# A change to a kernel

A Trainium2 kernel in Tile for eight cores. Each change is traced through the code before it is run; then its result is given, and at the end why.

## The reference

~~~python
import numpy as np
import jax
import jax.numpy as jnp
def _softmax(x, axis=-1):
    return jax.nn.softmax(x, axis=axis)
def _gelu(x):
    return jax.nn.gelu(x, approximate=True)
def _silu(x):
    return jax.nn.silu(x)
def _sigmoid(x):
    return jax.nn.sigmoid(x)
def _layernorm(x, axis=-1, eps=1e-05):
    m = jnp.mean(x, axis=axis, keepdims=True)
    v = jnp.var(x, axis=axis, keepdims=True)
    return (x - m) / jnp.sqrt(v + eps)
def _scatter_add(tgt, idx, src, axis=0):
    return tgt.at[idx].add(src)
def _segment_sum(src, seg, n):
    return jax.ops.segment_sum(src, seg, n)
kernel_name = 'mk_cond_resid_d1_seqx_r8_198ce9'
def setup_float32(seed: int=0):
    np.random.seed(seed)
    _w = jnp.asarray
    def _rec_inputs():
        import jax
        import jax.numpy as jnp
        _rk = jax.random.key(0)
        x = 7.22e-05 + 1 * jax.random.normal(jax.random.fold_in(_rk, 1), (32, 128, 128), jnp.float32)
        _lenS = 128 - jax.random.randint(jax.random.fold_in(_rk, 7), (32,), 0, max(1, 128 // 4) + 1, jnp.int32)
        _lenS2 = 128 - jax.random.randint(jax.random.fold_in(_rk, 8), (32,), 0, max(1, 128 // 4) + 1, jnp.int32)
        cond_8 = -0.104238 + 1.01173 * jax.random.normal(jax.random.fold_in(_rk, 11), (32, 8), jnp.float32)
        return (x, cond_8)
    x, cond_8 = _rec_inputs()
    def _L0_cond_setup():
        import jax, jax.numpy as jnp
        import numpy as np
        TOP_K = 2
        NUM_MOE_LAYERS = 12
        def _gemma_mlp(x, gate_w, up_w, down_w):
            g = jnp.einsum('bsh,hi->bsi', x, gate_w)
            u = jnp.einsum('bsh,hi->bsi', x, up_w)
            return jnp.einsum('bsi,ih->bsh', jax.nn.gelu(g, approximate=True) * u, down_w)
        key = jax.random.key(0)
        ks = jax.random.split(key, 8)
        B, S, H, I, E = (32, 32, 128, 512, 8)
        std = 0.02
        return {'x': jax.random.normal(ks[0], (B, S, H), jnp.float32), 'router_logits': jax.random.normal(ks[1], (B, E), jnp.float32), 'skill_gate': jax.random.normal(ks[2], (E, H, I), jnp.float32) * std, 'skill_up': jax.random.normal(ks[3], (E, H, I), jnp.float32) * std, 'skill_down': jax.random.normal(ks[4], (E, I, H), jnp.float32) * std, 'shared_gate': jax.random.normal(ks[5], (H, I), jnp.float32) * std, 'shared_up': jax.random.normal(ks[6], (H, I), jnp.float32) * std, 'shared_down': jax.random.normal(ks[7], (I, H), jnp.float32) * std}
    _L0_cond_all = _L0_cond_setup()
    _L0_cond_in = {k: v for k, v in _L0_cond_all.items() if k in ('skill_gate', 'skill_up', 'skill_down', 'shared_gate', 'shared_up', 'shared_down')}
    del _L0_cond_all
    return {'x': x, 'cond_8': cond_8, 'L0_cond_skill_gate': _L0_cond_in['skill_gate'], 'L0_cond_skill_up': _L0_cond_in['skill_up'], 'L0_cond_skill_down': _L0_cond_in['skill_down'], 'L0_cond_shared_gate': _L0_cond_in['shared_gate'], 'L0_cond_shared_up': _L0_cond_in['shared_up'], 'L0_cond_shared_down': _L0_cond_in['shared_down']}
def reference_float32(x, cond_8, L0_cond_skill_gate, L0_cond_skill_up, L0_cond_skill_down, L0_cond_shared_gate, L0_cond_shared_up, L0_cond_shared_down):
    import jax
    import jax.numpy as jnp
    def _L0_cond_ref(x, router_logits, skill_gate, skill_up, skill_down, shared_gate, shared_up, shared_down):
        import jax, jax.numpy as jnp
        import numpy as np
        TOP_K = 2
        NUM_MOE_LAYERS = 12
        def _gemma_mlp(x, gate_w, up_w, down_w):
            g = jnp.einsum('bsh,hi->bsi', x, gate_w)
            u = jnp.einsum('bsh,hi->bsi', x, up_w)
            return jnp.einsum('bsi,ih->bsh', jax.nn.gelu(g, approximate=True) * u, down_w)
        B = x.shape[0]
        E = skill_gate.shape[0]
        rw = jax.nn.softmax(router_logits.astype(jnp.float32), axis=-1)
        w, sel = jax.lax.top_k(rw, TOP_K)
        w = w / w.sum(axis=-1, keepdims=True)
        w = w.astype(x.dtype)
        scale = 1.0 / NUM_MOE_LAYERS
        w = scale * w + (1.0 - scale) * jax.lax.stop_gradient(w)
        dense_w = jnp.zeros((B, E), x.dtype).at[jnp.arange(B)[:, None], sel].add(w)
        def step(acc, params):
            g, u, d, we = params
            return (acc + we[:, None, None] * _gemma_mlp(x, g, u, d), None)
        out, _ = jax.lax.scan(step, jnp.zeros_like(x), (skill_gate, skill_up, skill_down, dense_w.T))
        out = out + _gemma_mlp(x, shared_gate, shared_up, shared_down)
        return out
    x = x + _L0_cond_ref(x, cond_8, L0_cond_skill_gate, L0_cond_skill_up, L0_cond_skill_down, L0_cond_shared_gate, L0_cond_shared_up, L0_cond_shared_down)
    return x
_drawn_inputs = setup_float32
def setup_float32(seed=0):
    import zlib
    import numpy as np
    out = dict(_drawn_inputs(seed))
    spreads = {}
    factors = {'cond_8': 7.115,
     'L0_cond_skill_gate': 6.409,
     'L0_cond_skill_up': 6.323,
     'L0_cond_skill_down': 6.326,
     'L0_cond_shared_gate': 4.734,
     'L0_cond_shared_up': 4.652,
     'L0_cond_shared_down': 4.649}
    for name, (base, spread) in spreads.items():
        noise = np.random.default_rng([zlib.crc32(name.encode()), seed]).standard_normal(out[name].shape)
        drawn = base * np.exp(spread * noise) if base else spread * noise
        out[name] = jnp.asarray(drawn.astype(out[name].dtype))
    for name, factor in factors.items():
        out[name] = (out[name] * factor).astype(out[name].dtype)
    return out
def setup_inputs():
    return {k: jnp.asarray(v).astype(jnp.bfloat16) for k, v in setup_float32(0).items()}
def reference(**inputs):
    out = reference_float32(**{k: v.astype(jnp.float32) for k, v in inputs.items()})
    return jax.tree.map(lambda v: v.astype(jnp.bfloat16), out)
~~~

## The kernel

This version passes the check below.

~~~python
from concourse import mybir, bass
from concourse.libnrt import PhysicalAddress, logical_to_physical_core_id
from concourse.kernels.custom_comms.operand import get_peer_info
from concourse.masks import make_identity
PAIR = ("core_a", "core_b")
E = mybir.EngineType
BF = mybir.dt.bfloat16
F32 = mybir.dt.float32
I32 = mybir.dt.int32
U32 = mybir.dt.uint32
ACTF = mybir.ActivationFunctionType
ALU = mybir.AluOpType
def input_shard_spec():
    return {
        "x": (PAIR, None, None),
        "cond_8": (PAIR, None),
        "L0_cond_skill_gate": (None, None, "hbm"),
        "L0_cond_skill_up": (None, None, "hbm"),
        "L0_cond_skill_down": (None, "hbm", None),
        "L0_cond_shared_gate": (None, "hbm"),
        "L0_cond_shared_up": (None, "hbm"),
        "L0_cond_shared_down": ("hbm", None),
    }
def _address(arm, rank):
    base = arm.logical - arm.logical % 8
    return PhysicalAddress.from_phys(
        logical_to_physical_core_id(base + rank, arm.node_id_4), arm.node_id_4
    )
def _route(arm, rank):
    p = get_peer_info(arm.pa, _address(arm, rank))
    return dict(pid=p.peer_pid, routing_id=p.peer_routing_id, dma_engine_mask=p.peer_dma_mask)
def _engines(src_pa, dst_pa):
    return get_peer_info(src_pa, dst_pa).peer_dma_mask.bit_count()
def kernel(tc, ins, outs):
    nc = tc.nc
    out = outs[0]
    x, cond = ins["x"], ins["cond_8"]
    with (
        tc.sbuf_pool(name="sb", bufs=1) as pool,
        tc.sbuf_pool(name="act", bufs=6) as apool,
        tc.psum_pool(name="psg", bufs=2) as gpool,
        tc.psum_pool(name="psu", bufs=3) as upool,
        tc.psum_pool(name="acc", bufs=1) as cpool,
    ):
        xn = pool.tile([128, 1024], BF, name="xn")
        ident = pool.tile([128, 128], BF, name="ident")
        cb = pool.tile([8, 8], BF, name="cb")
        sg = pool.tile([128, 256], BF, name="sg")
        su = pool.tile([128, 256], BF, name="su")
        sd = pool.tile([128, 2, 128], BF, name="sd")
        wgu = pool.tile([128, 2, 8 * 256], BF, name="wgu")
        wd = pool.tile([128, 8 * 256], BF, name="wd")
        sgu = {b: pool.tile([128, 2, 256], BF, name=f"sgu{b}") for b in range(1, 8)}
        sdn = {b: pool.tile([128, 256], BF, name=f"sdn{b}") for b in range(8)}
        xT = pool.tile([128, 2, 512], BF, name="xT")
        xw = pool.tile([128, 2, 2, 512], BF, name="xw")
        mx = pool.tile([8, 8], BF, name="mx")
        mi = pool.tile([8, 8], U32, name="mi")
        place = pool.tile([8, 12], BF, name="place")
        vals = pool.tile([8, 4], BF, name="vals")
        spread = pool.tile([8, 4, 12], BF, name="spread")
        ones = pool.tile([8, 128], BF, name="ones")
        dd = pool.tile([128, 8], F32, name="dd")
        th = pool.tile([128, 8], F32, name="th")
        wts = pool.tile([128, 16], F32, name="wts")
        offs = pool.tile([128, 16], I32, name="offs")
        junk = pool.tile([128, 512], BF, name="junk")
        jact = pool.tile([128, 1], F32, name="jact")
        part = [pool.tile([128, 128], BF, name=f"part{i}") for i in range(4)]
        recv = [pool.tile([128, 128], BF, name=f"recv{i}") for i in range(4)]
        ys = [pool.tile([128, 128], BF, name=f"y{i}") for i in range(4)]
        gat = [pool.tile([64, 8, 2, 128], BF, name=f"gat{i}") for i in range(4)]
        nc.sync.dma_start(
            out=xn[:].rearrange("p (g f) -> p g f", g=2),
            in_=x.rearrange("b s h -> (b s h)").rearrange("(g p f) -> p g f", g=2, p=128),
        )
        nc.sync.dma_start(out=cb[:], in_=cond[:, :])
        nc.sync.dma_start(out=sg[:], in_=ins["L0_cond_shared_gate"][:, :])
        nc.sync.dma_start(out=su[:], in_=ins["L0_cond_shared_up"][:, :])
        Wv = wgu[:].rearrange("p g (e f) -> p g e f", e=8)
        for e in (slice(0, 2), slice(2, 4), slice(4, 6), slice(6, 8)):
            nc.sync.dma_start(out=Wv[:, 0, e], in_=ins["L0_cond_skill_gate"][e].rearrange("e h i -> h e i"))
        nc.sync.dma_start(
            out=sd[:], in_=ins["L0_cond_shared_down"].rearrange("(p c) h -> p c h", c=2)
        )
        nc.sync.dma_start(out=Wv[:, 1], in_=ins["L0_cond_skill_up"].rearrange("e h i -> h e i"))
        nc.sync.dma_start(
            out=wd[:].rearrange("p (e f) -> p e f", e=8),
            in_=ins["L0_cond_skill_down"].rearrange("e (p c) h -> p e (c h)", c=2),
        )
        nc.vector.memset(junk[:], 0.0)
        make_identity(nc, ident[:])
        nc.scalar.activation(jact[:], junk[:, 0:1], ACTF.Gelu_apprx_tanh)
        own_p = nc.tensor.partition_id() & 1
        accP = cpool.tile([128, 512], F32, name="accP")
        accO = [cpool.tile([128, 256], F32, name=f"accO{i}") for i in range(2)]
        def own_acc(i):
            return (accP, 0) if i == 3 else (accO[i % 2], i // 2 * 128)
        with tc.collective(
            replica_groups=[list(range(8))],
            shared_outs=[t[:] for t in recv + gat],
            sems=8,
        ) as cc, tc.manual_schedule(engines={E.PE, E.DVE, E.Activation, E.Pool}):
            jp = gpool.tile([128, 512], F32, name="g")
            for _ in range(5):
                nc.tensor.matmul(jp[:, 0:512], lhsT=junk[:, 0:128], rhs=junk[:], start=True, stop=True)
            xps = [upool.tile([128, 512], F32, name="u"), accP]
            for s in range(2):
                xv = xps[s][:].rearrange("h (b o p e) -> h e o b p", b=4, o=2, e=2)
                g = 1 - own_p if s == 0 else own_p
                for j in range(4):
                    nc.tensor.matmul(
                        xv[:, j // 2, j % 2], lhsT=xn[:, bass.ds(g * 512 + j * 128, 128)], rhs=ident[:],
                        start=True, stop=True,
                    )
            nc.vector.memset(ones[:], 1.0)
            nc.vector.tensor_copy(place[:, 0:8], ident[0:8, 0:8])
            nc.vector.tensor_copy(place[:, 8:12], ident[0:8, 0:4])
            nc.vector.max(out=mx[:], in_=cb[:])
            nc.vector.max_index(out=mi[:], in_max=mx[:], in_values=cb[:])
            nc.vector.tensor_copy(vals[:, 2:4], mx[:, 0:2])
            nc.vector.tensor_scalar(vals[:, 0:2], mi[:, 0:2], 256, None, op0=ALU.mult)
            nc.vector.tensor_tensor(
                out=spread[:], in0=place[:].unsqueeze(1).to_broadcast([8, 4, 12]),
                in1=vals[:].unsqueeze(2).to_broadcast([8, 4, 12]), op=ALU.mult,
            )
            routes = accO[0]
            nc.tensor.matmul(
                routes[:, 0:32].rearrange("p (v b) -> p v b", v=4), lhsT=ones[:],
                rhs=spread[:, :, bass.ds((1 - own_p) * 4, 8)], start=True, stop=True,
            )
            for i in range(2):
                nc.scalar.copy(xT[:, 0, i * 256:(i + 1) * 256], xps[0][:, i * 256:(i + 1) * 256])
            nc.vector.tensor_copy(offs[:], routes[:, 0:16])
            nc.vector.tensor_copy(dd[:], routes[:, 16:24])
            nc.vector.tensor_tensor(out=dd[:], in0=dd[:], in1=routes[:, 24:32], op=ALU.subtract)
            nc.vector.tensor_copy(xT[:, 1, 0:256], xps[1][:, 0:256])
            def scale_x(s, ks):
                for k in ks:
                    nc.gpsimd.tensor_tensor(
                        out=xw[:, s, k, :].rearrange("h (b t) -> h b t", b=4),
                        in0=xT[:, s, :].rearrange("h (b t) -> h b t", b=4),
                        in1=wts[:, k * 8 + s * 4:k * 8 + (s + 1) * 4].unsqueeze(2).to_broadcast([128, 4, 128]),
                        op=ALU.mult,
                    )
            def offsets(engine, first, end):
                _, vals = nc.values_load_multi_w_load_instructions(
                    offs[0:1, first:end], engines=[engine], min_val=0, max_val=7 * 256,
                    skip_runtime_bounds_check_because="an index that max_index finds among 8 columns, times 256",
                )
                return list(vals)
            off_v, off_g, off_a, off_p = {}, {}, {}, {}
            by_act, by_dve, by_pool = (nc.scalar.copy, off_a), (nc.vector.tensor_copy, off_v), (nc.gpsimd.tensor_copy, off_g)
            def fetch_gu(b, by):
                copy, off = by
                copy(sgu[b][:], wgu[:, :, bass.ds(off[b], 256)])
            def fetch_part(b, by, which):
                copy, off = by
                copy(sgu[b][:, which], wgu[:, which, bass.ds(off[b], 256)])
            def fetch_down(b, by):
                copy, off = by
                copy(sdn[b][:], wd[:, bass.ds(off[b], 256)])
            def gate_up(b, k, which, c):
                if k == 0 or b == 0:
                    return wgu[:, which, c:][:, bass.ds(off_p[b, k], 128, 2)]
                return sgu[b][:, which, c:256:2]
            def down_w(b, k, c):
                if k == 0:
                    return wd[:, c * 128:][:, bass.ds(off_p[b, k], 128)]
                return sdn[b][:, c * 128:(c + 1) * 128]
            started = set()
            def down(bank, lo, n, lhsT, rhs, stop=False):
                nc.tensor.matmul(
                    bank[:, lo:lo + n], lhsT=lhsT, rhs=rhs, start=bank.name not in started, stop=stop,
                    skip_group_check=True,
                )
                started.add(bank.name)
            units = [("s", 0, 0, 0, 256), ("s", 0, 0, 256, 256), ("s", 0, 1, 0, 512)]
            units += [("s", 1, c, 0, 512) for c in range(2)]
            ALL = ((0, 0), (1, 0), (0, 1), (1, 1))
            units += [("r", s, b, ALL) for s, b in ((0, 0), (0, 1), (0, 2), (1, 0), (0, 3), (1, 1))]
            units += [("r", 1, 2, ((k, 0), (k, 1))) for k in range(2)]
            units += [("r", 1, 3, ((k, 0), (k, 1))) for k in range(2)]
            hs = {}
            def weigh():
                nc.scalar.activation(th[:], dd[:], ACTF.Tanh, scale=0.5)
                nc.vector.tensor_scalar(wts[:, 0:8], th[:], 0.5, 0.5, op0=ALU.mult, op1=ALU.add)
                nc.vector.tensor_scalar(wts[:, 8:16], th[:], -0.5, 0.5, op0=ALU.mult, op1=ALU.add)
            acts = {}
            def products(u, which, dst, fill):
                kind, s, i = u[:3]
                if kind == "s":
                    t0, width = u[3:]
                    nc.tensor.matmul(
                        dst[:, 0:width], lhsT=(sg, su)[which][:, i:256:2], rhs=xT[:, s, t0:t0 + width],
                        start=True, stop=True,
                    )
                    return width
                t = slice(i * 128, (i + 1) * 128)
                for q, (k, c) in enumerate(u[3]):
                    nc.tensor.matmul(
                        dst[:, q * 128:(q + 1) * 128], lhsT=gate_up(s * 4 + i, k, which, c),
                        rhs=xw[:, s, k, t] if which else xT[:, s, t], start=True, stop=True,
                    )
                    if fill:
                        for each in fill.pop(0):
                            each()
                return 128 * len(u[3])
            def gate_stage(u, fill):
                gp = gpool.tile([128, 512], F32, name="g")
                width = products(u, 0, gp, fill)
                a = apool.tile([128, 512], BF, name="a")
                nc.scalar.activation(a[:, 0:width], gp[:, 0:width], ACTF.Gelu_apprx_tanh)
                acts[u] = a
            def mult_stage(u, fill):
                up = upool.tile([128, 512], F32, name="u")
                width = products(u, 1, up, fill)
                h = apool.tile([128, 512], BF, name="h")
                nc.vector.tensor_tensor(
                    out=h[:, 0:width], in0=up[:, 0:width], in1=acts.pop(u)[:, 0:width], op=ALU.mult
                )
                hs[u] = h
            def up_stage(u, fill=(), between=()):
                fill = list(fill)
                gate_stage(u, fill)
                for each in between:
                    each()
                mult_stage(u, fill)
            def shared_down(u, tokens=range(4)):
                _, s, i, t0, width = u
                h = hs[u]
                for q in range(width // 128):
                    if t0 // 128 + q in tokens:
                        bank, lo = (accP, t0 + q * 128) if s == 0 else own_acc(q)
                        yield lambda bank=bank, lo=lo, q=q: down(bank, lo, 128, h[:, q * 128:(q + 1) * 128], sd[:, i, :])
            def down_stage(u):
                kind, s, i = u[:3]
                if kind == "s":
                    for each in shared_down(u):
                        each()
                    return
                h = hs.pop(u)
                b = s * 4 + i
                bank, lo = (accP, i * 128) if s == 0 else own_acc(i)
                order = list(enumerate(u[3]))
                if s == 0:
                    order.sort(key=lambda each: each[1])
                for q, (k, c) in order:
                    last = k == 1 and c == 1 and (s == 0 and i == 3 or s == 1 and i > 0)
                    down(bank, lo, 128, h[:, q * 128:(q + 1) * 128], down_w(b, k, c), stop=last)
                if s == 0:
                    nc.scalar.copy(part[i][:], bank[:, lo:lo + 128])
            def add_shared(i):
                started.discard(accP.name)
                for u in S[3:]:
                    for each in shared_down(u, (i,)):
                        each()
            def add_residual(i):
                bank, lo = own_acc(i)
                down(bank, lo, 128, xT[:, 1, i * 128:(i + 1) * 128], ident[:])
            def add_recv(i):
                bank, lo = own_acc(i)
                down(bank, lo, 128, ident[:], recv[i][:])
            def pull(i, copy):
                bank, lo = own_acc(i)
                copy(ys[i][:], bank[:, lo:lo + 128])
            def pull_sum(i):
                bank, lo = own_acc(i)
                nc.vector.tensor_tensor(out=ys[i][:], in0=bank[:, lo:lo + 128], in1=recv[i][:], op=ALU.add)
            def home(arm, i):
                r = arm.logical % 8
                for o in range(2):
                    cc.remote_dma(
                        gat[i][:, r, o, :], ys[i][o * 64:(o + 1) * 64, :], remote_sem=cc.sems[4 + i], **_route(arm, 0)
                    )
            def to_peer(arm, p):
                to = _route(arm, arm.logical % 8 ^ 1)
                cc.remote_dma(recv[p][:], part[p][:], remote_sem=cc.sems[p], **to)
                return to["dma_engine_mask"].bit_count()
            act, dve = nc.scalar.copy, nc.vector.tensor_copy
            S, R, O, H = units[:5], units[5:11], units[11:13], units[13:]
            up_stage(S[0], between=[weigh])
            up_stage(S[1])
            nc.scalar.copy(xT[:, 1, 256:512], xps[1][:, 256:512])
            scale_x(0, (0, 1))
            scale_x(1, (0, 1))
            off_g.update(zip(range(2, 8), offsets(E.Pool, 10, 16)))
            for j, v in enumerate(offsets(E.PE, 0, 10)):
                off_p[j % 8, j // 8] = v
            up_stage(S[2])
            off_v.update(zip(range(1, 5), offsets(E.DVE, 9, 13)))
            off_a.update(zip(range(2), offsets(E.Activation, 8, 10)))
            down_stage(S[0])
            up_stage(S[3])
            up_stage(S[4])
            fetch_gu(2, by_dve)
            fetch_gu(5, by_pool)
            fetch_down(2, by_pool)
            fetch_gu(6, by_pool)
            for each in shared_down(S[1]):
                each()
            fetch_part(1, by_act, 0)
            add_residual(0)
            up_stage(R[0], fill=[
                (lambda: add_residual(1),), (lambda: add_residual(2),), *((each,) for each in shared_down(S[2])),
            ])
            fetch_part(1, by_act, 1)
            fetch_gu(4, by_dve)
            up_stage(R[1], fill=[
                (), *((each,) for each in shared_down(S[3], range(3))), (),
                *((each,) for each in shared_down(S[4], range(3))),
            ])
            fetch_down(1, by_dve)
            fetch_gu(3, by_dve)
            fetch_down(0, by_act)
            up_stage(R[2])
            down_stage(R[0])
            up_stage(R[3])
            down_stage(R[1])
            for arm in tc.SwitchCoreId([E.Pool], n=128):
                for p in range(2):
                    k = to_peer(arm, p)
            for p in range(4):
                cc.wait_inc(cc.sems[p], k, acquire=[recv[p][:]])
            fetch_down(4, by_pool)
            fetch_gu(7, by_pool)
            fetch_down(3, by_pool)
            for b in range(5, 8):
                fetch_down(b, by_pool)
            up_stage(R[4])
            up_stage(R[5])
            down_stage(R[2])
            add_recv(0)
            down_stage(R[3])
            pull(0, act)
            up_stage(O[0])
            up_stage(O[1])
            down_stage(R[4])
            gate_stage(H[0], [])
            down_stage(R[5])
            pull_sum(1)
            gate_stage(H[1], [])
            mult_stage(H[0], [])
            mult_stage(H[1], [])
            add_recv(2)
            down_stage(O[0])
            down_stage(O[1])
            pull(2, act)
            add_shared(3)
            add_residual(3)
            down_stage(H[0])
            add_recv(3)
            down_stage(H[1])
            pull(3, act)
            outv = out.rearrange("(r b) (p o) h -> b p r (o h)", b=4, o=2)
            for arm in tc.SwitchCoreId([E.Pool, E.SP], n=128):
                to_peer(arm, 2)
                home(arm, 0)
                to_peer(arm, 3)
                for b in range(1, 4):
                    home(arm, b)
                if arm.logical % 8 == 0:
                    total = 2 * sum(_engines(_address(arm, q), arm.pa) for q in range(8))
                    for b in range(4):
                        cc.wait_inc(cc.sems[4 + b], total, acquire=[gat[b][:]])
                        nc.sync.dma_start(out=outv[b], in_=gat[b][:].rearrange("p r o h -> p r (o h)"))
~~~

## The check

Each version is built for the chip and then run in the instruction-level simulator with its race detector on. The run must end, and the outputs must be finite and agree with the reference within bounds. A version can fail by a data race, a semaphore race, a deadlock, NaN or inf, wrong values, a read of memory that it has not written, or a refusal by the build. The simulator fills memory that was never written with NaN and refuses most reads of bytes that still belong to an earlier tile. Tile gives a tile its slot at its first write; tiles of one tag take their slots in the order in which the code first writes them, while other ready work may be reordered; a deadlock over slots is found when the kernel is built.

## Change 1, to the kernel above

~~~diff
--- before.py
+++ after.py
@@ -178,7 +178,8 @@
             units = [("s", 0, 0, 0, 256), ("s", 0, 0, 256, 256), ("s", 0, 1, 0, 512)]
             units += [("s", 1, c, 0, 512) for c in range(2)]
             ALL = ((0, 0), (1, 0), (0, 1), (1, 1))
-            units += [("r", s, b, ALL) for s, b in ((0, 0), (0, 1), (0, 2), (1, 0), (0, 3), (1, 1))]
+            units += [("r", 0, 0, ALL), ("r", 0, 1, ((0, 0), (0, 1), (1, 0), (1, 1)))]
+            units += [("r", s, b, ALL) for s, b in ((0, 2), (1, 0), (0, 3), (1, 1))]
             units += [("r", 1, 2, ((k, 0), (k, 1))) for k in range(2)]
             units += [("r", 1, 3, ((k, 0), (k, 1))) for k in range(2)]
             hs = {}
@@ -306,10 +307,8 @@
             ])
             fetch_part(1, by_act, 1)
             fetch_gu(4, by_dve)
-            up_stage(R[1], fill=[
-                (), *((each,) for each in shared_down(S[3], range(3))), (),
-                *((each,) for each in shared_down(S[4], range(3))),
-            ])
+            late = [each for each in shared_down(S[4], range(3))]
+            up_stage(R[1], fill=[*((each,) for each in shared_down(S[3], range(3))), (), (), late])
             fetch_down(1, by_dve)
             fetch_gu(3, by_dve)
             fetch_down(0, by_act)
~~~

### Trace

1. Hunk 1 splits the `units +=` line for the six "r" units. `R[1]` keeps s=0, b=1 but changes its pair tuple from ALL, which is (0,0),(1,0),(0,1),(1,1), to (0,0),(0,1),(1,0),(1,1). It touches the column layout of R[1]'s `g`, `u`, `a` and `h` tiles, and the times at which `wgu` and `sgu[1]` are read. Hunk 2 replaces R[1]'s eight-entry `fill` by six entries, with a new list `late` holding three calls. It touches the PE order of matmuls into `accO[0]` and `accO[1]`.

2. Slices of `units`: the first new line adds two tuples and the second adds four, giving (0,0),(0,1),(0,2),(1,0),(0,3),(1,1) as before. `R = units[5:11]` is still six entries, O is 11:13 and H is 13 onward. All tuples stay distinct, so the keys of `acts` and `hs` do not collide.

3. Does R[1]'s new layout stay consistent across gate, up and down? `products` puts pair q in `dst[:, q * 128:(q + 1) * 128]` from `u[3]` for both which=0 and which=1. So columns 0, 128, 256 and 384 hold (0,0),(0,1),(1,0),(1,1) in both `gp` and `up`, and `h` multiplies matching columns. `down_stage` enumerates the same tuple; for s=0 it sorts by (k,c), which now leaves q = 0,1,2,3. Pair (1,0) reads `h[:, 256:384]` with `down_w(1, 1, 0)` = `sdn[1][:, 0:128]`. The rhs for the up product is `xw[:, 0, k, t]`, chosen by the same k. The layout agrees.

4. Operand sources. For k=0 the weight is `wgu` at `off_p[1, 0]`, defined since `offsets(E.PE, 0, 10)` covers j=1. For k=1 and b=1 it is `sgu[1]`. `fetch_part(1, by_act, 0)` precedes `up_stage(R[0]...)`, and `fetch_part(1, by_act, 1)` precedes `up_stage(R[1]...)`. Reads of `sgu[1]` move from q=1,3 to q=2,3, later than before; both halves have writers ahead of them in the code, and Tile supplies the waits. No unwritten bytes are read.

5. Could `start=True` on four regions of one bank lose data? The Trainium skill's PSUM page says `first_mm` clears bits over the bank, not data. Each 128-column region receives a single matmul, so nothing accumulates after a clear. Permuting the regions changes no sum.

6. Fill by hand. Entries: S3q0, S3q1, S3q2, (), (), late. The gate pops one per q: S3 tokens 0, 1, 2, then (). The list is shared with `mult_stage`: q=0 pops (), q=1 pops `late` and runs its three calls. At q=2 and q=3 the list is empty and `if fill:` skips the pop. Six calls run, the same number as before, none dropped and none doubled.

7. Do the lambdas keep their values inside a list comprehension? `shared_down` yields `lambda bank=bank, lo=lo, q=q`; h and i belong to that generator's own frame and never change. `hs[S[3]]` and `hs[S[4]]` were set by the two `up_stage` calls before R[0], and `shared_down` does not pop them. `late` collides with no other name.

8. Accumulator banks. Token 0 is `accO[0]` at 0, token 1 is `accO[1]` at 0, token 2 is `accO[0]` at 128. `add_residual(0)` before R[0] and `add_residual(1)` in R[0]'s fill put both names in `started`; `add_residual(2)` then writes `accO[0]` at 128 without start, onto cleared bits. All moved shared calls come later, so none carries start and each adds. The first reader of those banks, `pull(0, act)`, is far below. Only PE touches them here, and matmuls complete in program order.

9. Could the reordering stall? The S3 and S4 calls need `h` tiles written by DVE in `up_stage(S[3])` and `up_stage(S[4])`, ahead of R[1]'s work on DVE. First writes of tags `g`, `a`, `u` and `h` keep their order. The last readers of S[3]'s and S[4]'s tiles remain in `add_shared(3)`, so slot lifetimes end where they did. No cycle appears.

10. Semaphores, remote DMAs and `wait_inc` lines are untouched. `down_stage(R[1])` still precedes `to_peer` for `part[1]`, and `last` is false for i=1 either way.

11. Weighing: the riskiest new piece is R[1]'s permuted `h` against its down weights, closed by `for q, (k, c) in order` drawing q and (k,c) from the same tuple. The short fill is closed by `if fill:`. No fault was found; the forecast is a pass.

Verdict before the run: it passes the check (chance of passing: 96 in 100).

### Result

The version passed the check.

## Why change 1 passed

A near version gave wrong values:

~~~text
AssertionError: relative error 2.339812e-01 > 2e-2
assert 0.23398122364513407 < 0.02
~~~

From that version to this one:

~~~diff
--- before.py
+++ after.py
@@ -310,10 +310,4 @@
             late = [each for each in shared_down(S[4], range(3))]
             up_stage(R[1], fill=[*((each,) for each in shared_down(S[3], range(3))), (), (), late])
-            fetch_part(1, by_act, 1)
-            fetch_gu(4, by_dve)
-            up_stage(R[1], fill=[
-                (), *((each,) for each in shared_down(S[3], range(3))), (),
-                *((each,) for each in shared_down(S[4], range(3))),
-            ])
             fetch_down(1, by_dve)
             fetch_gu(3, by_dve)
~~~

The change could most easily have broken in the shared-expert sums for core-owned tokens 0 to 2. `shared_down` yields one `down` call per token, and each adds to `accO[0]` or `accO[1]` without `start`, so every extra run adds another copy.

The edit replaces one `up_stage(R[1], ...)` by another. Its six entries, S[3] three times, `()`, `()`, `late`, are popped four in the gate stage and two in the up stage, so each of the six calls runs once. R[1]'s new pair order is safe because `products` and `down_stage` both enumerate `u[3]`.

The near version keeps the new `up_stage(R[1], ...)` and also the old one with its eight entries. The second call recomputes the same `h`, and the repeated `fetch_part` and `fetch_gu(4, by_dve)` copy the same bytes. Its fill, however, runs the six shared products again. Tokens 0 to 2 of each core's own half get this core's slice of the shared MLP twice (the peer's slice, through `recv`, still comes once), while token 3, from `add_shared(3)`, gets it once. The message's relative error, 2.339812e-01 against 2e-2, fits that doubling; it does not name the tokens.

The deciding rule is the code's accumulation, with the Trainium skill's PSUM statement that a matmul without `first_mm` adds where the bit is set.

On a chip. No chip run of this version is shown, and a pass in the simulator leaves that open.

The trace in hindsight. The forecast was right. Step 6 decided it: popping the six entries by hand shows six calls, none doubled, which is the count the near version breaks. Steps 3 and 8 close the layout and accumulation. Step 8 has one false phrase: "The first reader of those banks, `pull(0, act)`, is far below". `routes = accO[0]` is read by DVE earlier, in two `tensor_copy` lines and one `tensor_tensor`; `pull(0, act)` is only the first reader after the moved calls. The conclusion stands, since those reads precede `add_residual(0)`, which starts the bank afresh. The pass settles step 9's question of a stall for this build.

To carry over. When calls that accumulate into PSUM are moved between fill lists, count over the whole program how often each one runs, and confirm that the old call site is gone: a repeated `up_stage` recomputes `h` harmlessly, but its fill adds again.
